# A change to a kernel

A Trainium2 kernel in Tile. Each change is traced through the code before it is run; then its result is given, and at the end why.

## The kernel

This version passes the check below.

~~~python
from contextlib import ExitStack
import concourse.bass as bass
import concourse.tile as tile
from concourse import mybir
from concourse.bass import ts
from concourse.masks import make_identity
from concourse._compat import with_exitstack
F32 = mybir.dt.float32
AF = mybir.ActivationFunctionType
ALU = mybir.AluOpType
AX = mybir.AxisListType
P = 128
G = 4
EPS = 1e-5
NEG = -1.0e9
@with_exitstack
def kernel_body(
    ctx: ExitStack,
    tc: tile.TileContext,
    x: bass.AP,
    adj: bass.AP,
    wq0: bass.AP,
    wk0: bass.AP,
    wv0: bass.AP,
    wq1: bass.AP,
    bq1: bass.AP,
    wk1: bass.AP,
    bk1: bass.AP,
    wv1: bass.AP,
    bv1: bass.AP,
    out: bass.AP,
):
    nc = tc.nc
    B, N, D = x.shape
    assert N == P and B % G == 0
    KD = D // P
    H, HD = 8, 64
    NH = KD
    NG = B // G
    HF = D // 2
    PSUM = bass.MemoryType.PSUM
    const = ctx.enter_context(tc.tile_pool(name="const", bufs=1))
    xpool = ctx.enter_context(tc.tile_pool(name="xpool", bufs=10))
    hpool = ctx.enter_context(tc.tile_pool(name="hpool", bufs=1))
    ppool = ctx.enter_context(tc.tile_pool(name="ppool", bufs=1))
    rpool = ctx.enter_context(tc.tile_pool(name="rpool", bufs=4))
    npool = ctx.enter_context(tc.tile_pool(name="npool", bufs=3))
    tpool = ctx.enter_context(tc.tile_pool(name="tpool", bufs=2))
    wpool = ctx.enter_context(tc.tile_pool(name="wpool", bufs=3))
    work = ctx.enter_context(tc.tile_pool(name="work", bufs=2))
    small = ctx.enter_context(tc.tile_pool(name="small", bufs=8))
    scratch = ctx.enter_context(
        tc.tile_pool(name="scratch", bufs=4, space=bass.MemoryType.DRAM)
    )
    ps_mm = ctx.enter_context(tc.tile_pool(name="ps_mm", bufs=4, space=PSUM))
    ps_s = ctx.enter_context(tc.tile_pool(name="ps_s", bufs=1, space=PSUM))
    ps_o = ctx.enter_context(tc.tile_pool(name="ps_o", bufs=2, space=PSUM))
    x_tiles = {}
    def load(g: int):
        for b in range(G):
            xb = xpool.tile([P, D], F32, tag="xb", name=f"xb_{g}_{b}")
            nc.sync.dma_start(xb, x[g * G + b])
            x_tiles[g, b] = xb
    load(0)
    ident = const.tile([P, P], F32, tag="ident", name="ident")
    make_identity(nc, ident)
    ones = const.tile([P, 1], F32, tag="ones", name="ones")
    nc.vector.memset(ones, 1.0)
    mhalf = const.tile([P, G], F32, tag="mhalf", name="mhalf")
    nc.vector.memset(mhalf, -0.5)
    W11, W21, W22, T1, T2, T3, T4N = range(7)
    wc = {
        n: const.tile([P, 7, 2, HF], F32, tag=f"wc_{n}", name=f"wc_{n}") for n in ("a", "v0", "q", "k", "v1")
    }
    def sums(n: str, w12, eng):
        c = wc[n]
        eng.tensor_tensor(c[:, T1], w12, c[:, W11], ALU.subtract)
        eng.tensor_tensor(c[:, T2], c[:, W22], c[:, T1], ALU.subtract)
        eng.tensor_tensor(c[:, T3], c[:, W22], w12, ALU.subtract)
        eng.tensor_tensor(c[:, T4N], c[:, W21], c[:, T2], ALU.subtract)
    raw = {}
    for name, w, tag in (("q", wq0, "pq"), ("k", wk0, "pk"), ("v", wv0, "pv0")):
        t = ppool.tile([P, KD, D], F32, tag=tag, name=f"raw_{name}")
        nc.scalar.dma_start(t, w.rearrange("(k p) d -> p k d", p=P))
        raw[name] = t
    adj_sb = const.tile([P, P], F32, tag="adj", name="adj_sb")
    nc.scalar.dma_start(adj_sb, adj)
    w12 = {}
    for name, w in (("q", wq1), ("k", wk1), ("v1", wv1)):
        wr = w.rearrange("(k p) d -> p k d", p=P)
        nc.scalar.dma_start(wc[name][:, W11 : W21 + 1].rearrange("p h k d -> p (h k) d"), wr[:, :, 0:HF])
        nc.scalar.dma_start(wc[name][:, W22], wr[:, 2:4, HF:D])
        w12[name] = rpool.tile([P, 2, HF], F32, tag="r", name=f"w12_{name}")
        nc.scalar.dma_start(w12[name], wr[:, 0:2, HF:D])
    bq_sb = const.tile([P, NH], F32, tag="bq", name="bq_sb")
    nc.gpsimd.dma_start(bq_sb, bq1.rearrange("(e p) -> p e", p=P))
    bk_sb = const.tile([P, NH], F32, tag="bk", name="bk_sb")
    nc.gpsimd.dma_start(bk_sb, bk1.rearrange("(e p) -> p e", p=P))
    bv_sb = const.tile([P, H * HD], F32, tag="bv", name="bv_sb")
    nc.gpsimd.dma_start(bv_sb, bv1.partition_broadcast(P))
    mask = const.tile([P, P], F32, tag="mask", name="mask")
    nc.vector.tensor_scalar(mask, adj_sb, 0.0, NEG, ALU.is_equal, ALU.mult)
    def place(n: str, m: int, ps, w12, copy):
        copy(wc[n][:, W11 if m < 2 else W21, m % 2, :], ps[:, 0:HF])
        copy(w12[:, m, :] if m < 2 else wc[n][:, W22, m % 2, :], ps[:, HF:D])
    a12 = npool.tile([P, 2, HF], F32, tag="e", name="a12")
    for m in range(KD):
        pa = ps_mm.tile([P, D], F32, tag="mm", name=f"pa_{m}")
        for k in range(KD):
            nc.tensor.matmul(
                pa, lhsT=raw["q"][:, k, ts(m, P)], rhs=raw["k"][:, k, :],
                start=(k == 0), stop=(k == KD - 1),
            )
        place("a", m, pa, a12, nc.vector.tensor_copy)
    sums("a", a12, nc.vector)
    v12 = npool.tile([P, 2, HF], F32, tag="e", name="v12")
    for m in range(KD):
        pt = ps_mm.tile([P, KD, P], F32, tag="mm", name=f"pwv_{m}")
        for k in range(KD):
            nc.tensor.transpose(pt[:, k, :], raw["v"][:, k, ts(m, P)], ident)
        place("v0", m, pt.rearrange("p k e -> p (k e)"), v12, nc.scalar.copy)
    sums("v0", v12, nc.gpsimd)
    SC = HD**-0.5
    nc.gpsimd.tensor_scalar(wc["q"][:, 0:3], wc["q"][:, 0:3], SC, None, ALU.mult)
    nc.gpsimd.tensor_scalar(w12["q"], w12["q"], SC, None, ALU.mult)
    nc.gpsimd.tensor_scalar(bq_sb, bq_sb, SC, None, ALU.mult)
    for n in ("q", "k", "v1"):
        sums(n, w12[n], nc.gpsimd)
    EN = mybir.EngineType
    TB, BK = 4, 32
    def move_blocks(src, n: int, name: str):
        f = 8 * BK // n
        d = scratch.tile([n, P, TB, f], F32, tag=f"d{n}", name=f"d_{name}")
        nc.sync.dma_start(d.rearrange("n p j f -> p n (j f)"), src.rearrange("p n j f -> p n (j f)"))
        u = tpool.tile([P, n * TB, f], F32, tag="u", name=f"u_{name}")
        dv = d.rearrange("n (i q) j f -> j q (n i) f", q=BK)
        for j in range(TB):
            nc.sync.dma_start(u[j * BK : (j + 1) * BK], dv[j])
        return u
    class Product:
        def __init__(self, layer, n: str, dest, turned: bool, bias=None, name: str = ""):
            self.h, self.c, self.dest, self.turned = layer, wc[n], dest, turned
            self.bias, self.name, self.ps, self.r = bias, name, {}, {}
        def quarter(self, i, j):
            if self.turned:
                return self.dest[:, 2 * j : 2 * j + 2, i * HF : (i + 1) * HF]
            return self.dest[:, 2 * i : 2 * i + 2, j * HF : (j + 1) * HF]
        def mm(self, bank: str, w: int, xs, first: bool):
            if first:
                self.ps[bank] = ps_mm.tile([P, 2, HF], F32, tag="mm", name=f"{self.name}_{bank}")
            ps = self.ps[bank]
            for m in range(2):
                for k in range(2):
                    ws, xk = self.c[:, w, k, :], xs[:, k, :]
                    lhsT, rhs = (ws[:, ts(m, P)], xk) if self.turned else (xk[:, ts(m, P)], ws)
                    nc.tensor.matmul(
                        ps[:, m, :], lhsT=lhsT, rhs=rhs,
                        start=first and m == 0 and k == 0, stop=k == 1, skip_group_check=True,
                    )
            return ps
        def copy(self, to, ps, j):
            if self.bias is None:
                nc.scalar.copy(to, ps)
            elif self.turned:
                for m in range(2):
                    nc.scalar.activation(
                        to[:, m, :], ps[:, m, :], AF.Identity,
                        bias=self.bias[:, 2 * j + m : 2 * j + m + 1],
                    )
            else:
                row = self.bias[:, j * HF : (j + 1) * HF]
                nc.vector.tensor_tensor(to, ps, row[:, None, :].to_broadcast([P, 2, HF]), ALU.add)
        def keep(self, key: str, ps, j):
            self.r[key] = rpool.tile([P, 2, HF], F32, tag="r", name=f"{self.name}_{key}")
            self.copy(self.r[key], ps, j)
        def add(self, i, j, ps, key: str):
            nc.vector.tensor_tensor(self.quarter(i, j), ps, self.r.pop(key), ALU.add)
        def P1(self):
            self.keep("r1", self.mm("x", W11, self.h.x11, True), 0)
        def P2(self):
            self.add(0, 0, self.mm("y", W21, self.h.x12, True), "r1")
        def P5(self):
            self.keep("r5", self.mm("z", T1, self.h.s[0], True), 1)
        def P6(self):
            self.keep("r2", self.mm("x", T2, self.h.s[1], False), 1)
        def P3(self):
            self.add(0, 1, self.mm("z", W22, self.h.s[3], False), "r2")
        def P7(self):
            self.add(1, 1, self.mm("x", T3, self.h.s[2], False), "r5")
        def P4(self):
            self.copy(self.quarter(1, 0), self.mm("x", T4N, self.h.x22, False), 0)
    class Layer:
        n: int
        def __init__(self, g: int):
            n, self.g = self.n, g
            self.mv = small.tile([P, G, 2], F32, tag=f"mv{n}", bufs=2, name=f"mv{n}_{g}")
            self.rstd = small.tile([P, G], F32, tag=f"rstd{n}", bufs=2, name=f"rstd{n}_{g}")
            self.shift = small.tile([P, G], F32, tag=f"shift{n}", bufs=2, name=f"shift{n}_{g}")
            self.half = {}
        def norm(self, b):
            n, g = self.n, self.g
            st = small.tile([P, 6], F32, tag=f"st{n}", name=f"st{n}_{g}_{b}")
            nc.vector.bn_stats(st, x_tiles[g, b])
            nc.vector.bn_aggr(self.mv[:, b, :], st)
            if b % 2:
                two = slice(b - 1, b + 1)
                mean, rstd, shift = self.mv[:, two, 0], self.rstd[:, two], self.shift[:, two]
                nc.gpsimd.tensor_scalar(rstd, self.mv[:, two, 1], EPS, None, ALU.add)
                nc.gpsimd.tensor_tensor(rstd, rstd, mhalf[:, 0:2], ALU.pow)
                nc.vector.scalar_tensor_tensor(shift, mean, -1.0, rstd, ALU.mult, ALU.mult)
        def turn(self, i):
            n, g = self.n, self.g
            hn = npool.tile([P, 2, TB, KD, BK], F32, tag="e", name=f"hn{n}_{g}_{i}")
            for r in range(2):
                b = 2 * i + r
                nc.scalar.activation(
                    hn[:, r], x_tiles[g, b].rearrange("p (k j q) -> p j k q", j=TB, q=BK), AF.Relu,
                    bias=self.shift[:, b : b + 1], scale=self.rstd[:, b : b + 1],
                )
            u = move_blocks(hn.rearrange("p n j k q -> p n j (k q)"), 2, f"h{n}_{g}_{i}")
            half = hpool.tile([P, KD, HF], F32, tag=f"h{n}{i}", name=f"h{n}_{g}_{i}")
            nc.vector.transpose(
                half.rearrange("p k (t i) -> p t k i", i=BK), u.rearrange("p t (k q) -> p t k q", q=BK)
            )
            self.half[i] = half
            if i == 0:
                self.x11, self.x12 = half[:, 0:2, :], half[:, 2:4, :]
            else:
                self.x21, self.x22 = half[:, 0:2, :], half[:, 2:4, :]
        def sums(self):
            n, g = self.n, self.g
            self.s = {
                i: hpool.tile([P, 2, HF], F32, tag=f"s{n}{i}", name=f"s{n}_{g}_{i}")
                for i in ((0, 1, 2, 3) if n == 0 else (0, 1, 3))
            }
            if n:
                self.s[2] = self.x21
            for i, u, v, op in (
                (0, self.x21, self.x22, ALU.add),
                (1, self.s[0], self.x11, ALU.subtract),
                (3, self.x12, self.s[1], ALU.subtract),
                (2, self.x11, self.x21, ALU.subtract),
            ):
                nc.vector.tensor_tensor(self.s[i], u, v, op)
        def turned(self, k, b):
            return self.half[b // 2][:, k, ts(b % 2, P)]
    class Layer0(Layer):
        n = 0
        def start(self):
            g = self.g
            self.gT = ppool.tile([P, KD, G * P], F32, tag="pgv", name=f"gT_{g}")
            self.v = ppool.tile([P, G, D], F32, tag="pv0", name=f"v0_{g}")
            self.G = Product(self, "a", self.gT, True, name=f"pg_{g}")
            self.V = Product(self, "v0", self.v, False, name=f"pv0_{g}")
        def R(self):
            pr = ps_o.tile([P, G, P], F32, tag="po", name=f"pr_{self.g}")
            for b in range(G):
                for k in range(KD):
                    nc.tensor.matmul(
                        pr[:, b, :], lhsT=self.turned(k, b), rhs=self.gT[:, k, ts(b, P)],
                        start=(k == 0), stop=(k == KD - 1),
                    )
            self.rel = work.tile([P, G, P], F32, tag="rel", bufs=1, name=f"rel_{self.g}")
            nc.vector.tensor_tensor(
                self.rel, pr, adj_sb[:, None, :].to_broadcast([P, G, P]), ALU.mult
            )
            self.sq = work.tile([P, G, P], F32, tag="sq", bufs=1, name=f"sq_{self.g}")
            nc.scalar.activation(self.sq, self.rel, AF.Square)
        def N(self):
            pn = ps_o.tile([P, G], F32, tag="po", name=f"pn_{self.g}")
            for b in range(G):
                nc.tensor.matmul(
                    pn[:, b : b + 1], lhsT=self.sq[:, b, :], rhs=ones, start=True, stop=True
                )
            self.rn = small.tile([P, G], F32, tag="rn", name=f"rn_{self.g}")
            nc.vector.tensor_copy(self.rn, pn)
            nc.gpsimd.tensor_tensor(self.rn, self.rn, mhalf, ALU.pow)
        def O(self, b):
            po = ps_o.tile([P, D], F32, tag="po", name=f"po0_{self.g}_{b}")
            nc.tensor.matmul(po, lhsT=self.rel[:, b, :], rhs=self.v[:, b, :], start=True, stop=True)
            xb = x_tiles[self.g, b]
            nc.vector.scalar_tensor_tensor(xb, po, self.rn[:, b : b + 1], xb, ALU.mult, ALU.add)
    class Layer1(Layer):
        n = 1
        def start(self):
            g = self.g
            self.qT = ppool.tile([P, NH, G * P], F32, tag="pq", name=f"qT_{g}")
            self.kT = ppool.tile([P, NH, G * P], F32, tag="pk", name=f"kT_{g}")
            self.Q = Product(self, "q", self.qT, True, bq_sb, name=f"pq_{g}")
            self.K = Product(self, "k", self.kT, True, bk_sb, name=f"pk_{g}")
            self.rs, self.wT = {}, {}
        def start_v(self):
            self.v = ppool.tile([P, G, D], F32, tag="pgv", name=f"v1_{self.g}")
            self.V = Product(self, "v1", self.v, False, bv_sb, name=f"pv1_{self.g}")
        def S(self, b):
            g = self.g
            pss = ps_s.tile([P, 2, NH, P], F32, tag="ps", name=f"pss_{g}_{b}")
            for k in range(NH):
                for r in range(2):
                    rows = slice(r * HD, (r + 1) * HD)
                    nc.tensor.matmul(
                        pss[:, r, k, :],
                        lhsT=self.qT[rows, k, ts(b, P)], rhs=self.kT[rows, k, ts(b, P)],
                        start=True, stop=True,
                    )
            sc = pss.rearrange("p r k j -> p (r k) j")
            nc.vector.tensor_tensor(sc, sc, mask[:, None, :].to_broadcast([P, H, P]), ALU.add)
            nmax = small.tile([P, H], F32, tag="nmax", bufs=2, name=f"nmax_{g}_{b}")
            nc.vector.tensor_reduce(nmax, sc, AX.X, ALU.max, negate=True)
            total = small.tile([P, H], F32, tag="total", bufs=2, name=f"total_{g}_{b}")
            e = npool.tile([P, TB, H, BK], F32, tag="e", name=f"e_{g}_{b}")
            for i in range(H):
                nc.scalar.activation(
                    e[:, :, i, :], sc[:, i, :].rearrange("p (j q) -> p j q", q=BK), AF.Exp,
                    bias=nmax[:, i : i + 1], accum_out=total[:, i : i + 1],
                )
            self.rs[b] = small.tile([P, H], F32, tag="rs", bufs=4, name=f"rs_{g}_{b}")
            nc.vector.reciprocal(self.rs[b], total)
            u = move_blocks(e.rearrange("p j h q -> p (j h q)").rearrange(
                "p (n j f) -> p n j f", n=1, j=TB), 1, f"w_{g}_{b}")
            self.wT[b] = wpool.tile([P, H, P], F32, tag="wT", name=f"wT_{g}_{b}")
            nc.vector.transpose(
                self.wT[b].rearrange("p h (t i) -> p t h i", i=BK),
                u.rearrange("p t (h q) -> p t h q", q=BK),
            )
        def A(self, b):
            g, wT, xb = self.g, self.wT.pop(b), x_tiles.pop((self.g, b))
            po = ps_o.tile([P, NH, 2, HD], F32, tag="po", name=f"po1_{g}_{b}")
            for k in range(NH):
                for r in range(2):
                    nc.tensor.matmul(
                        po[:, k, r, :],
                        lhsT=wT[:, r * NH + k, :], rhs=self.v[:, b, ts(2 * k + r, HD)],
                        start=True, stop=True,
                    )
            o = work.tile([P, NH, 2, HD], F32, tag="o", name=f"o_{g}_{b}")
            nc.vector.tensor_tensor(
                o, po,
                self.rs.pop(b).rearrange("p (r k) -> p k r", r=2)[:, :, :, None].to_broadcast(
                    [P, NH, 2, HD]
                ),
                ALU.mult,
            )
            nc.gpsimd.tensor_tensor(xb, xb, o.rearrange("p k r d -> p (k r d)"), ALU.add)
            nc.gpsimd.dma_start(out[g * G + b], xb)
    ORDER = """
        m.sums l.Q.P1 l.Q.P2 p.A2 l.Q.P5 l.Q.P6 l.Q.P3 p.A3 l.Q.P7 l.K.P1 l.Q.P4 l.K.P2 l.K.P5 l.K.P6
        l.K.P3 l.K.P7 m.start m.G.P1 l.K.P4 m.G.P2 l.S0 m.G.P5 m.G.P6 m.G.P3 m.G.P7 l.S1 m.V.P1
        m.G.P4 m.V.P2 m.R m.V.P5 m.N m.V.P6 l.S2 m.V.P3 m.V.P7 m.O0 m.O1 n.norm0 n.norm1 n.turn0
        m.V.P4 l.start_v l.V.P1 m.O2 m.O3 n.norm2 n.norm3 n.turn1 l.V.P2 l.S3 l.V.P5 l.V.P6
        l.V.P3 l.A0 l.V.P7 l.A1 l.V.P4 n.sums n.start
        f.norm0 f.norm1 f.norm2 f.norm3 f.turn0 f.turn1
    """.split()
    LAST = """
        l.Q.P1 p.A2 l.Q.P2 p.A3 l.Q.P5 l.Q.P6 l.Q.P3 l.Q.P7 l.K.P1 l.Q.P4 l.K.P2 l.K.P5 l.K.P6
        l.K.P3 l.K.P7 l.start_v l.V.P1 l.K.P4 l.S0 l.V.P2 l.V.P5 l.S1 l.V.P6 l.V.P3 l.V.P7
        l.S2 l.V.P4 l.A0 l.S3 l.A1 l.A2 l.A3
    """.split()
    def run(order, **who):
        for step in order:
            name, *path = step.split(".")
            at = who.get(name)
            if at is None:
                continue
            if len(path) == 2:
                getattr(getattr(at, path[0]), path[1])()
            elif path[0][-1].isdigit():
                getattr(at, path[0][:-1])(int(path[0][-1]))
            else:
                getattr(at, path[0])()
    with tc.manual_schedule(engines={EN.PE}):
        p, l, m = None, None, Layer0(0)
        for b in range(G):
            m.norm(b)
        m.turn(0)
        m.turn(1)
        for g in range(NG):
            if g + 1 < NG:
                load(g + 1)
            n = Layer1(g)
            f = Layer0(g + 1) if g + 1 < NG else None
            run(ORDER, p=p, l=l, m=m, n=n, f=f)
            p, l, m = l, n, f
        run(LAST, p=p, l=l)
_INS = [
    "x", "adj", "L0_gnn_Wq", "L0_gnn_Wk", "L0_gnn_Wv",
    "L1_gnn_Wq", "L1_gnn_bq", "L1_gnn_Wk", "L1_gnn_bk", "L1_gnn_Wv", "L1_gnn_bv",
]
def kernel(**inputs):
    import numpy as _np
    import concourse.bacc as _bacc
    import concourse.tile as _tile
    from concourse import mybir as _mybir
    from concourse.bass_utils import run_bass_kernel_spmd as _run
    nc = _bacc.Bacc("TRN2", target_bir_lowering=False, num_devices=1)
    arrays, args = {}, []
    for name in _INS:
        a = _np.ascontiguousarray(inputs[name])
        arrays[f"in_{name}_dram"] = a
        args.append(
            nc.dram_tensor(f"in_{name}_dram", a.shape, _mybir.dt.from_np(a.dtype), kind="ExternalInput").ap()
        )
    shape = inputs["x"].shape
    out = nc.dram_tensor("out_0_dram", shape, _mybir.dt.float32, kind="ExternalOutput").ap()
    with _tile.TileContext(nc) as tc:
        kernel_body(tc, *args, out)
    r = _run(nc, [arrays], core_ids=[0])
    return r.results[0]["out_0_dram"]
~~~

## The check

Each version is built for the chip and then run in the instruction-level simulator with its race detector on. The run must end, and the outputs must be finite and agree with the reference within bounds. A version can fail by a data race, a semaphore race, a deadlock, NaN or inf, wrong values, a read of memory that it has not written, or a refusal by the build. The simulator fills memory that was never written with NaN and refuses most reads of bytes that still belong to an earlier tile. Tile gives a tile its slot at its first write; tiles of one tag take their slots in the order in which the code first writes them, while other ready work may be reordered; a deadlock over slots is found when the kernel is built.

## Change 1, to the kernel above

~~~diff
--- before.py
+++ after.py
@@ -56,12 +56,12 @@
     ps_s = ctx.enter_context(tc.tile_pool(name="ps_s", bufs=1, space=PSUM))
     ps_o = ctx.enter_context(tc.tile_pool(name="ps_o", bufs=2, space=PSUM))
     x_tiles = {}
-    def load(g: int):
-        for b in range(G):
-            xb = xpool.tile([P, D], F32, tag="xb", name=f"xb_{g}_{b}")
-            nc.sync.dma_start(xb, x[g * G + b])
-            x_tiles[g, b] = xb
-    load(0)
+    def load(g: int, b: int, queue):
+        xb = xpool.tile([P, D], F32, tag="xb", name=f"xb_{g}_{b}")
+        queue.dma_start(xb, x[g * G + b])
+        x_tiles[g, b] = xb
+    for i in range(2 * G):
+        load(i // G, i % G, nc.sync)
     ident = const.tile([P, P], F32, tag="ident", name="ident")
     make_identity(nc, ident)
     ones = const.tile([P, 1], F32, tag="ones", name="ones")
@@ -131,7 +131,7 @@
     def move_blocks(src, n: int, name: str):
         f = 8 * BK // n
         d = scratch.tile([n, P, TB, f], F32, tag=f"d{n}", name=f"d_{name}")
-        nc.sync.dma_start(d.rearrange("n p j f -> p n (j f)"), src.rearrange("p n j f -> p n (j f)"))
+        nc.scalar.dma_start(d.rearrange("n p j f -> p n (j f)"), src.rearrange("p n j f -> p n (j f)"))
         u = tpool.tile([P, n * TB, f], F32, tag="u", name=f"u_{name}")
         dv = d.rearrange("n (i q) j f -> j q (n i) f", q=BK)
         for j in range(TB):
@@ -197,6 +197,8 @@
             self.rstd = small.tile([P, G], F32, tag=f"rstd{n}", bufs=2, name=f"rstd{n}_{g}")
             self.shift = small.tile([P, G], F32, tag=f"shift{n}", bufs=2, name=f"shift{n}_{g}")
             self.half = {}
+        def load(self, b):
+            load(self.g, b, nc.gpsimd)
         def norm(self, b):
             n, g = self.n, self.g
             st = small.tile([P, 6], F32, tag=f"st{n}", name=f"st{n}_{g}_{b}")
@@ -344,15 +346,15 @@
             nc.gpsimd.tensor_tensor(xb, xb, o.rearrange("p k r d -> p (k r d)"), ALU.add)
             nc.gpsimd.dma_start(out[g * G + b], xb)
     ORDER = """
-        m.sums l.Q.P1 l.Q.P2 p.A2 l.Q.P5 l.Q.P6 l.Q.P3 p.A3 l.Q.P7 l.K.P1 l.Q.P4 l.K.P2 l.K.P5 l.K.P6
-        l.K.P3 l.K.P7 m.start m.G.P1 l.K.P4 m.G.P2 l.S0 m.G.P5 m.G.P6 m.G.P3 m.G.P7 l.S1 m.V.P1
+        l.Q.P1 f.load2 f.load3 l.Q.P2 l.K.P1 l.K.P2 p.A2 l.sums l.Q.P5 m.norm0 m.norm1 m.turn0
+        l.Q.P6 l.Q.P3 p.A3 l.Q.P7 m.norm2 m.norm3 m.turn1 l.K.P5 l.Q.P4 l.K.P6 l.K.P3 m.sums
+        l.K.P7 m.start m.G.P1 l.K.P4 m.G.P2 l.S0 m.G.P5 e.load0 e.load1 m.G.P6 m.G.P3 m.G.P7 l.S1 m.V.P1
         m.G.P4 m.V.P2 m.R m.V.P5 m.N m.V.P6 l.S2 m.V.P3 m.V.P7 m.O0 m.O1 n.norm0 n.norm1 n.turn0
-        m.V.P4 l.start_v l.V.P1 m.O2 m.O3 n.norm2 n.norm3 n.turn1 l.V.P2 l.S3 l.V.P5 l.V.P6
-        l.V.P3 l.A0 l.V.P7 l.A1 l.V.P4 n.sums n.start
-        f.norm0 f.norm1 f.norm2 f.norm3 f.turn0 f.turn1
+        m.V.P4 l.start_v l.V.P1 m.O2 m.O3 n.norm2 n.norm3 n.turn1 l.V.P2 l.V.P5 l.V.P6 l.S3
+        l.V.P3 l.A0 l.V.P7 l.A1 l.V.P4 n.start
     """.split()
     LAST = """
-        l.Q.P1 p.A2 l.Q.P2 p.A3 l.Q.P5 l.Q.P6 l.Q.P3 l.Q.P7 l.K.P1 l.Q.P4 l.K.P2 l.K.P5 l.K.P6
+        l.Q.P1 l.Q.P2 l.K.P1 l.K.P2 p.A2 l.sums l.Q.P5 l.Q.P6 l.Q.P3 p.A3 l.Q.P7 l.K.P5 l.Q.P4 l.K.P6
         l.K.P3 l.K.P7 l.start_v l.V.P1 l.K.P4 l.S0 l.V.P2 l.V.P5 l.S1 l.V.P6 l.V.P3 l.V.P7
         l.S2 l.V.P4 l.A0 l.S3 l.A1 l.A2 l.A3
     """.split()
@@ -368,19 +370,17 @@
                 getattr(at, path[0][:-1])(int(path[0][-1]))
             else:
                 getattr(at, path[0])()
-    with tc.manual_schedule(engines={EN.PE}):
-        p, l, m = None, None, Layer0(0)
+    with tc.manual_schedule(engines={EN.PE, EN.SP, EN.Pool}):
+        p, l, m, f = None, None, Layer0(0), Layer0(1)
         for b in range(G):
             m.norm(b)
         m.turn(0)
         m.turn(1)
         for g in range(NG):
-            if g + 1 < NG:
-                load(g + 1)
             n = Layer1(g)
-            f = Layer0(g + 1) if g + 1 < NG else None
-            run(ORDER, p=p, l=l, m=m, n=n, f=f)
-            p, l, m = l, n, f
+            e = Layer0(g + 2) if g + 2 < NG else None
+            run(ORDER, p=p, l=l, m=m, n=n, f=f, e=e)
+            p, l, m, f = l, n, f, e
         run(LAST, p=p, l=l)
 _INS = [
     "x", "adj", "L0_gnn_Wq", "L0_gnn_Wk", "L0_gnn_Wv",
~~~

### Trace

**Step 1. Hunks in order.**
- Hunk 1: `load` becomes per tile with a chosen queue. Eight tiles, groups 0 and 1, load up front on `nc.sync`. Tag "xb", `bufs=10` unchanged.
- Hunk 2: the DRAM scratch write in `move_blocks` goes from `nc.sync` to `nc.scalar`; the read-back stays on sync.
- Hunk 3: a `load` method on `Layer`, on `nc.gpsimd`.
- Hunk 4: `ORDER` and `LAST` are reordered. `n.sums` becomes `l.sums`, the `f.norm`/`f.turn` steps become `m.norm`/`m.turn`, and `f.load2 f.load3` and `e.load0 e.load1` are new. Tags "mm", "r", "e", "h..", "s.." and "xb" are touched.
- Hunk 5: `manual_schedule` covers PE, SP and Pool; `f` starts as `Layer0(1)`, and `e` is `Layer0(g + 2)`.

**Step 2. Scratch write on the ACT queue.** Could the four reads `u[...] <- dv[j]` on sync overtake the write? Two queues give no order, and the Trainium skill's DMA page says even one queue gives none without the completion semaphore. Here `d` is a tile from `scratch`, so the read after write on it is tracked and gets a semaphore wait. SBUF to DRAM without a cast is legal from ACT. No fault.

**Step 3. Repeated norm and turn at g=0.** Before the loop `m.norm(b)` and both turns run for Layer0(0); `ORDER` then runs `m.norm0 m.norm1 m.turn0 m.norm2 m.norm3 m.turn1` on the same object. Are the values damaged? `x_tiles[0, b]` is first changed by `m.O`, which comes later, so the same statistics come out. New `half` tiles take tags h00 and h01, one slot each; the earlier ones have no later reader and are released. `m.sums` follows `m.turn1`, so it reads the new halves. Some tile names occur twice; the printed lines do not show how names are made unique. The work is wasted but gives the same values.

**Step 4. `l.sums` moved.** Layer 1 overwrites `x21` through `self.s[2] = self.x21`. `l.Q.P1`, `l.Q.P2`, `l.K.P1` and `l.K.P2` before it read only `x11` and `x12`, which `sums` does not write. P5, P6, P3 and P7 of both Q and K follow it. P4 reads `x22`, never written by `sums`. This is sound.

**Step 5. "mm" slots (4) and "r" slots (4).** Order: Q.x, Q.y, K.x, K.y, then Q.z. Q.y is free after the add of `l.Q.P2`, which precedes Q.P5 in the code, so Q.z has a slot. K.z comes after K.y and Q.z are released. G.x comes after Q.x ends at `l.Q.P4`. For "r": Q.r1 and K.r1 pop at their P2; Q.r5 and Q.r2 pop by `l.Q.P7`, before `l.K.P5`. At most two or so are live at once. Both tags fit.

**Step 6. Who loads each x tile?** Iteration g loads (g+1,2), (g+1,3) by `f` and (g+2,0), (g+2,1) by `e`. `m.norm` in iteration g needs (g,0..3): 0 and 1 from iteration g-2, 2 and 3 from g-1, group 1's first two from the start. No read lacks a writer. A tile ends only in `A`: `x_tiles.pop(...)`, then the Pool add and `nc.gpsimd.dma_start(out[g * G + b], xb)`.

**Step 7. "xb" slots by hand, iteration 0.** Up front: (0,0..3) and (1,0..3), 8 slots. `f.load2 f.load3`, with f=Layer0(1), loads (1,2) and (1,3) again into new tiles: 10 slots. The old (1,2) and (1,3) have only their load as accessor and drop out of `x_tiles`, so those two slots return. With at least three groups, `e.load0 e.load1` takes them for (2,0) and (2,1). `l` is None, so no `A` step runs. At the end the live tiles are group 0: 4, group 1: 4, group 2: 2. That is all ten.

**Step 8. Iteration 1.** p=None, l=Layer1(0), m=Layer0(1), f=Layer0(2). The second step is `f.load2`, loading (2,2) on gpsimd. Which slot can it have? Group 0 is still needed by `l.A0 l.A1` in this same iteration and by `p.A2 p.A3` in the next. Group 1 is needed by `m.norm` and later. Group 2's pair is needed by iteration 2. No slot is free until `l.A0`'s Pool add and store are done.

Those two instructions sit near the end of `ORDER`, after `f.load2`, on the same engine. `with tc.manual_schedule(engines={EN.PE, EN.SP, EN.Pool})` fixes Pool to program order, so the store cannot go ahead of the load. The load waits for the slot, the slot waits for the store, and the store waits behind the load. This is a cycle.

**Step 9. Does any escape exist?** Could the old order avoid it? Before, the load was on sync and neither SP nor Pool was fixed, so Pool could run `A` while a load waited. That freedom is gone. In steady state the count is worse: before iteration g the live tiles are 2 of g-2, 4 of g-1, 4 of g and 2 of g+1, which is 12 against 10. The only escape is the group count: with B=8, NG=2, `e` is always None and `f` is None at g=1, so no eleventh live tile is asked for. B is not in the printed lines; prefetching two groups ahead only makes sense with NG above 2.

**Step 10. Remaining places.** SP in program order issues x loads, then `u` reads; each `u` read depends on an earlier ACT write of `d`, and its "u" slot is freed by an earlier DVE transpose, so SP likely adds no cycle of its own. Setup on Pool (`sums`, scaling) precedes the loop as written. No SBUF pool grows.

**Step 11. Weighing.** The one fault found is met on every schedule once three groups exist: `f.load2` of iteration 1 needs an eleventh "xb" tile while the release lies behind it on Pool. Nothing earlier fails. The forecast is that slot allocation finds this cycle while building and reports a deadlock; the remaining chance rests on a batch of only two groups.

Verdict before the run: it deadlocks (chance of passing: 7 in 100).

### Result

The version deadlocked.

~~~text
DeadlockException: Deadlock detected!
Tile xb_2_2_532 (needed by I-533, InstDMACopy from kernel.py::61) is waiting for a slot of tag 'xb' of pool 'xpool' (bufs=10); all of that tag's slots are held by xb_0_0_96, xb_0_1_98, xb_0_2_100, xb_0_3_102, xb_1_0_104, xb_1_1_106, xb_1_2_291, xb_1_3_293, xb_2_0_367, xb_2_1_369.
If the tiles on a line above must be live at the same time, raise bufs= for their tag or give some of them another tag.
  line 405, in kernel: with _tile.TileContext(nc) as tc:
~~~

## Trying a fix

Step 8 found this: `xb_2_2_532` is the load from `f.load2` in iteration 1, and the ten named holders are groups 0 and 1 plus `xb_2_0_367` and `xb_2_1_369`. Each pair of loads must follow two releasing `A` steps, one group ahead.

~~~diff
--- before.py
+++ after.py
@@ -199,5 +199,6 @@
             self.half = {}
         def load(self, b):
-            load(self.g, b, nc.gpsimd)
+            if (self.g, b) not in x_tiles:
+                load(self.g, b, nc.gpsimd)
         def norm(self, b):
             n, g = self.n, self.g
@@ -347,10 +348,10 @@
             nc.gpsimd.dma_start(out[g * G + b], xb)
     ORDER = """
-        l.Q.P1 f.load2 f.load3 l.Q.P2 l.K.P1 l.K.P2 p.A2 l.sums l.Q.P5 m.norm0 m.norm1 m.turn0
+        l.Q.P1 l.Q.P2 l.K.P1 l.K.P2 p.A2 l.sums l.Q.P5 m.norm0 m.norm1 m.turn0
         l.Q.P6 l.Q.P3 p.A3 l.Q.P7 m.norm2 m.norm3 m.turn1 l.K.P5 l.Q.P4 l.K.P6 l.K.P3 m.sums
-        l.K.P7 m.start m.G.P1 l.K.P4 m.G.P2 l.S0 m.G.P5 e.load0 e.load1 m.G.P6 m.G.P3 m.G.P7 l.S1 m.V.P1
+        l.K.P7 m.start m.G.P1 l.K.P4 m.G.P2 l.S0 m.G.P5 f.load0 f.load1 m.G.P6 m.G.P3 m.G.P7 l.S1 m.V.P1
         m.G.P4 m.V.P2 m.R m.V.P5 m.N m.V.P6 l.S2 m.V.P3 m.V.P7 m.O0 m.O1 n.norm0 n.norm1 n.turn0
         m.V.P4 l.start_v l.V.P1 m.O2 m.O3 n.norm2 n.norm3 n.turn1 l.V.P2 l.V.P5 l.V.P6 l.S3
-        l.V.P3 l.A0 l.V.P7 l.A1 l.V.P4 n.start
+        l.V.P3 l.A0 l.V.P7 l.A1 f.load2 f.load3 l.V.P4 n.start
     """.split()
     LAST = """
@@ -372,5 +373,5 @@
                 getattr(at, path[0])()
     with tc.manual_schedule(engines={EN.PE, EN.SP, EN.Pool}):
-        p, l, m, f = None, None, Layer0(0), Layer0(1)
+        p, l, m = None, None, Layer0(0)
         for b in range(G):
             m.norm(b)
@@ -379,7 +380,7 @@
         for g in range(NG):
             n = Layer1(g)
-            e = Layer0(g + 2) if g + 2 < NG else None
-            run(ORDER, p=p, l=l, m=m, n=n, f=f, e=e)
-            p, l, m, f = l, n, f, e
+            f = Layer0(g + 1) if g + 1 < NG else None
+            run(ORDER, p=p, l=l, m=m, n=n, f=f)
+            p, l, m = l, n, f
         run(LAST, p=p, l=l)
 _INS = [
~~~

An iteration now starts with at most 2 + 4 + 4 = 10 "xb" tiles. `p.A2 p.A3` free two before `f.load0 f.load1`, and `l.A0 l.A1` free two before `f.load2 f.load3`, so no Pool load waits for a later store. SBUF use is unchanged, and group 1 keeps its early loads. The remaining risk is a second cycle over "u", "h10" or "wT" under the fixed SP order; counting by code order finds none. Chance of passing: 77 in 100.

The patched version passed the check.

The pass confirms that the moved loads remove the cycle and that the patched version has no second deadlock; the patched version was not run on a chip. The patch cures the fault with SP and Pool still fixed. It gives up the two-group lead inside the loop. The guard and each moved pair were not run alone. The double `m.norm` and `m.turn` of group 0 still stand; dropping those before the loop would mend that waste.

## Why change 1 failed

A load can take a held slot only if the accessors of the tile that holds it can all finish without waiting for that load, directly or through the fixed order of an engine. Here they cannot: `EN.Pool` in `manual_schedule` keeps the add and the store in `A`, both on `nc.gpsimd`, behind the load. Before the change the loads were on `nc.sync` and only PE was fixed, so a waiting load did not hold back Pool.

On a chip. The build stops while the instructions are being ordered, so no program exists and nothing reaches a chip.

The trace in hindsight. Step 8 decided it, and step 7's count of ten live tiles holds. Recounted, step 9's 12 against 10 also holds: 2 + 4 + 4 + 2. B is not printed, so step 9's view that the batch has more than two groups was a guess; the request for a tile of group 2 settles that at least three exist. The ids in the message indicate that the reloaded copies of group 1's last two tiles are held and the first copies had gone, as step 7 assumed. Step 6's sentence that a tile ends only in `A` is too wide: those first copies have their load as their only accessor and are released without an `A` step. Step 3's doubt about repeated names is settled too: the patched version still turns group 0 twice under the same names, and it passed.

To carry over. When a prefetch moves further ahead and its engine is put under a fixed order, count the live tiles of its tag against `bufs` at each load for the first trips and a middle one. Then see whether the instruction that frees the next slot stands later on that same engine, or waits for the load through another one.
